# A change to a kernel

A Trainium2 kernel in raw Bass. Each change is traced through the code before it is run; then its result is given, and at the end why.

## The inputs

From the reference program:

~~~python
kernel_name = 'mk_vit_tower_cls_d1_tok_img768_r4_59e121'
~~~

The reference program's inputs, by name, type and shape:

~~~text
x: float32 [4, 3, 512, 192]
cls_tok: float32 [1, 1, 192]
L0_tok_freq_bands: float32 [6]
L0_tok_W: float32 [192, 6912]
L0_attn_norm1_w: float32 [192]
L0_attn_norm2_w: float32 [192]
L0_attn_wq: float32 [192, 512]
L0_attn_wk: float32 [192, 512]
L0_attn_wv: float32 [192, 192]
L0_attn_wo: float32 [192, 192]
L0_attn_bo: float32 [192]
L0_attn_u_param: float32 [8, 64]
L0_attn_v_param: float32 [8, 64]
L0_attn_w_pos: float32 [8, 64, 32]
L0_attn_w1: float32 [192, 384]
L0_attn_b1: float32 [384]
L0_attn_w2: float32 [384, 192]
L0_attn_b2: float32 [192]
L0_ffn_W1_w: float32 [192, 576]
L0_ffn_W1_b: float32 [576]
L0_ffn_W2_w: float32 [192, 192]
L0_ffn_W2_b: float32 [192]
L0_ffn_r_w: float32 [192, 8]
L0_ffn_r_b: float32 [8]
L0_ffn_fc_w: float32 [8, 192, 768]
L0_ffn_fc_b: float32 [8, 768]
L0_ffn_proj_w: float32 [8, 768, 192]
L0_ffn_proj_b: float32 [8, 192]
L0_ffn_ln1_w: float32 [192]
L0_ffn_ln1_b: float32 [192]
L0_ffn_ln2_w: float32 [192]
L0_ffn_ln2_b: float32 [192]
~~~

## The kernel

This version passes the check below. Parts that the changes do not touch are left out, as marked.

~~~python
from contextlib import ExitStack
import math
import numpy as np
import concourse.bass as bass
from concourse import mybir
ALU = mybir.AluOpType
ACT = mybir.ActivationFunctionType
AX = mybir.AxisListType
F32 = mybir.dt.float32
F32R = mybir.dt.float32r
BF16 = mybir.dt.bfloat16
U32 = mybir.dt.uint32
I32 = mybir.dt.int32
B = 4
N = 512
L = N + 1
D = 192
DC = D // 2
BANDS = 6
XK = 3 * D
PADL = L + 1
HALF = PADL // 2
PADX = PADL + 2
WINS = 2 * B
TOK = B * PADL
TILE = 112
TILES = [(t * TILE, min(TILE, L - t * TILE)) for t in range(5)]
NT = len(TILES)
WROWS = 112
H1, DK1, DV1, NPOS = 8, 64, 24, 32
REACH = 256
CHUNK, CHUNKS = 171, 3
POSW = (CHUNK - 1) * (CHUNKS - 1) + CHUNK
H2, DH2 = 12, 16
G4 = 4
VW = 32
FF1 = 2 * D
EXPERTS, TOPK, HID = 8, 2, 4 * D
HC = HID // 128
NO_SIGN = 0x7FFFFFFF
TWO_PI = 6.283185307179586
EPS = 1e-5
BIG = 1e30
GROUPS = [(c0, 2, f) for c0 in (0, 2) for f in range(BANDS)] + [(4, 1, j) for j in range(BANDS // 2)]
UNITS = [(c0 + i, f) for c0, n, f in GROUPS for i in range(n)]
NE = len(GROUPS)
NU = len(UNITS)
BLOCKS = ((0, 128), (128, 64))
class Shared:
# ... lines 50 to 55 stand in the diff
    x_in, w_in = [sem(f"x_in{c}") for c in range(5)], [sem(f"w_in{g}") for g in range(NE)]
    raw_in = [sem(f"raw_in{g}") for g in range(NE)]
    freq_in, ident_in, cls_in, zeroed = sem("freq_in"), sem("ident_in"), sem("cls_in"), sem("zeroed")
    consts_set, edges_set = sem("consts_set"), sem("edges_set")
    rounded, turn_done, aturn_done = sem("rounded"), sem("turn_done"), sem("aturn_done")
    sin_done, cos_done, feat_free, passed = sem("sin_done"), sem("cos_done"), sem("feat_free"), sem("turns_passed")
    w_hi, w_lo, hi_done, lo_done = sem("w_hi"), sem("w_lo"), sem("hi_done"), sem("feat_lo")
    pairs = [g for g in range(NE) if GROUPS[g][1] == 2]
    NPAIR = len(pairs)
    sums_done, tokens_done, stated, aggregated = sem("sums_done"), sem("tokens_done"), sem("stated"), sem("aggregated")
    rooted, inverted, y_ready, h1_ready = sem("rooted"), sem("inverted"), sem("y_ready"), sem("h1_ready")
    h1_flipped, h1_out, kept = sem("h1_flipped"), sem("h1_out"), sem("kept")
    cls_stated, cls_rooted, cls_rows, cls_flipped, cls_cols_set, cls_set = (
        sem("cls_stated"), sem("cls_rooted"), sem("cls_rows"), sem("cls_flipped"), sem("cls_cols_set"), sem("cls_set"))
    attn_in, merge_in, merged, merged_out = sem("attn_in"), sem("merge_in"), sem("merged"), sem("merged_out")
    rows_in, base_set = sem("rows_in"), sem("base_set")
    h1_hi, x_first_in, attn_raw_in, attn_hi, attn_lo, merged_hi = (
        sem("h1_hi"), sem("x_first_in"), sem("attn_raw_in"), sem("attn_hi"), sem("attn_lo"), sem("merged_hi"))
    last_group = [max(g for g, (c0, n, _) in enumerate(GROUPS) if c0 <= c < c0 + n) for c in range(5)]
    first_unit = [sum(n for _, n, _ in GROUPS[:g]) for g in range(NE)]
    with ExitStack() as ctx:
        sb = lambda n, sh, dt=F32: ctx.enter_context(nc.sbuf_tensor(n, sh, dt))
        sb("place_rest", [128, 12 * 2 * D - 3 * PADX])
        place = s.place
        raw = place[:, :].rearrange("p (g j n) -> p g j n", g=NPAIR, j=2)
        raw_q, raw_k = (place[:, 2 * H1 * DK1 * i:2 * H1 * DK1 * (i + 1)].rearrange("p (c n) -> p c n", c=2) for i in range(2))
        raw_v = place[:, 4 * H1 * DK1:4 * H1 * DK1 + 2 * H1 * DV1].rearrange("p (c n) -> p c n", c=2)
        x = sb("x", [128, 5, N])
        w = sb("w", [128, 2 * NE, D])
        h1x, h1_stored = s.h1x, s.h1_stored
        feat = sb("feat", [128, NF, 2, 2, N])
        w_parts = sb("w_parts", [128, NPAIR, 2, 2, D], F32R)
        parts = sb("parts", [128, NF, 2, 2, N], F32R)
        near = sb("near", [128, NF, 2, N], I32)
        turn = sb("turn", [128, NF, 2, N])
# ... lines 91 to 112 left out
        def _(sp):
# ... lines 114 to 116 left out
            for g in range(NE):
# ... lines 118 to 124 left out
                if g == 1:
                    sp.dma_start(s.ident[:, :], s.d["ident"]).then_inc(ident_in, 16)
# ... lines 127 to 172 left out
        def _(pool):
# ... lines 174 to 184 left out
        def _(dve):
            dve.memset(half_pi[:, :], TWO_PI / 4).then_inc(consts_set, 1)
            dve.memset(eps[:, 0:1], EPS).then_inc(consts_set, 1)
            dve.memset(eps[:, 1:2], EPS * EPS).then_inc(consts_set, 1)
# ... lines 189 to 292 left out
            def cls_norm():
# ... lines 294 to 296 left out
                for k, row in enumerate((s.y_cls[:, :], cls_row[:, 1, :])):
# ... lines 298 to 347 left out
        def _(act):
# ... lines 349 to 371 left out
            def take_h1(i):
                act.wait_ge(h1_stored, i * 16 + 16)
                for c, (_, rows) in enumerate(BLOCKS):
# ... lines 375 to 380 left out
            act.wait_ge(consts_set, 3)
# ... lines 382 to 411 left out
        def _(pe):
# ... lines 413 to 455 left out
            def turn_over(i, src, out, ready, flipped, free, freed):
                pe.wait_ge(free, freed)
                for c, (c0, rows) in enumerate(BLOCKS):
                    for m in range(4):
                        if c == 0:
                            pe.wait_ge(ready, i * 4 + m + 1)
                        mm = pe.transpose(out[c][0:rows, 128 * m:128 * m + 128], src[:, m, c0:c0 + rows], s.ident[:, :])
# ... lines 463 to 466 left out
                for g in range(NE - NF, NE):
                    pe.wait_ge(sin_done, b * NE + g + 1)
                    pe.wait_ge(cos_done, b * NE + g + 1)
                for m in range(4):
                    for g in range(NE - NF, NE):
                        for j in range(2):
                            mm = pe.matmul(sums[m][:, 0:D], feat[:, g % NF, j, 0, 128 * m:128 * m + 128], w[:, 2 * g + j, :],
                                           start=False, stop=g == NE - 1 and j == 1)
                    mm.then_inc(sums_done, 1)
            def image(b, first, last=False):
                for g in range(NE - NF if last else NE):
                    group(b, g, first)
                    if not first and g == 6:
                        turn_h1(b - 1)
                    if first and g == 10:
                        pe.wait_ge(ident_in, 16)
                        pe.wait_ge(cls_rows, 2)
                        for c, (c0, rows) in enumerate(BLOCKS):
                            mm = pe.transpose(cls_flip[0:rows, c:c + 1], cls_row[:, 1, c0:c0 + rows], s.ident[0:1, 0:1])
                        mm.then_inc(cls_flipped, 1)
            image(0, True)
            pe.wait_ge(cls_cols_set, 2)
            with pe.Fori(1, B - 1) as b:
                image(b, False)
            image(B - 1, False, last=True)
            last_groups(B - 1)
            pe.wait_ge(merge_in, 48)
            pe.wait_ge(tokens_done, 4 * B)
            for c in range(2):
                for h in range(H1):
                    pe.matmul(s.bank[c][:, NPOS * h:NPOS * h + NPOS], wqT[:, h, c, :], wpos[:, h, :], start=True, stop=True)
            for h in range(H1):
                r = NPOS * (h % G4)
                mm = pe.matmul(s.bank[2][r:r + NPOS, h // G4:h // G4 + 1], wpos[:, h, :], vT[:, h:h + 1], start=True, stop=True,
# ... lines 501 to 506 stand in the diff
    LAG = 4
    LATE = 3
    RT, MR, TT = 4, 5, LATE + 1
    SLOTS = G4 + 1
    FIRST_SUM = G4 * NT + LATE
    SUMMING = {FIRST_SUM: (0, 1), FIRST_SUM + 1: (2, 3), FIRST_SUM + 2: (4,), FIRST_SUM + 3: (5, 6), FIRST_SUM + 4: (7, 8, 9)}
    SUMMED = {NT: 0, 2 * NT: 1}
    score_pair = lambda g: g % 2
    slot = lambda h: h if h < SLOTS else h - SLOTS
    by_vector = lambda g: g in (4, 6, 8) or g > AHEAD + 2 and g % 2 == 1
    vector_parts = lambda n: sum(by_vector(g) for g in range(n))
    scalar_parts = lambda n: n - vector_parts(n)
    RING = s.RING
    sem = lambda n: s.sem(f"a_{n}")
    (table_set, image_in, made, hi_done, prod_free, repeated_h, repeated_l, part1, rest1, part2, part3, stacked) = (
        sem("table_set"), sem("image_in"), sem("made"), sem("hi_done"),
        sem("prod_free"), sem("repeated_h"), sem("repeated_l"), sem("part1"), sem("rest1"), sem("part2"), sem("part3"),
        [sem(f"stacked{i}") for i in range(2)])
    (pos_done, pos_out_a, pos_out_d, scores_done, biased, exp_done, flipped, put_a, put_d) = (
        sem("pos_done"), sem("pos_out_a"), sem("pos_out_d"), sem("scores_done"), sem("biased"), sem("exp_done"),
        sem("flipped"), sem("put_a"), sem("put_d"))
    passed, cls_kept = sem("passed"), sem("cls_kept")
    stored, bias_in = [sem(f"stored{i}") for i in range(RING)], [sem(f"bias_in{i}") for i in range(MR)]
    (total_inv, weighed, values_done, values_out, wo_done, image_done, pad_set) = (
        sem("total_inv"), sem("weighed"), sem("values_done"), sem("values_out"), sem("wo_done"), sem("image_done"),
        sem("pad_set"))
    PRODS = [("p", 0), ("p", 1), ("q", 0), ("k", 0), ("v", (0, 1)), ("v", (2, 3)), ("v", (4,))] + [
        (k, p) for p in range(1, H1 // 2) for k in "qk"]
    EARLY = 4
    EARLY_TILES = {NG - 10: 0, NG - 7: 1, NG - 4: 2}
    LAST_EARLY = EARLY - 1
    early_pair = lambda n, first: (3, 1, 0, 2)[n] if first else 2
    late_pair = lambda n: (3, 1, 0, 3, 1, 0, 1, 2, 3)[n - EARLY]
    last_late = lambda n, pair: max([m for m in range(EARLY, n) if late_pair(m) == pair], default=None)
    BEHIND = ((5, 0), (5, 1), (6, 0), (7, 0), (7, 1), (8, 0), (8, 1), (9, 0), (9, 1), (10, 0))
    after_product = lambda n, w: [g for g, place in enumerate(BEHIND) if place == (n, w)]
    NP = len(PRODS)
    first_parts = lambda n: sum({"v": 0, "p": 1}.get(kind, 2) for kind, _ in PRODS[:n])
    NHI = first_parts(NP)
    with ExitStack() as ctx:
# ... lines 547 to 573 left out
        def _(sp):
# ... lines 575 to 620 left out
        def _(pool):
# ... lines 622 to 649 left out
        def _(pe):
            def product(i, n, pair, between=lambda w: None, windows=(0, 1)):
                kind, p = PRODS[n]
                wt = {"p": wqpos, "q": wq, "k": wk, "v": wv}[kind]
                for w in windows:
                    out = pairs[pair][w]
                    if kind != "v" or w < len(p):
                        for t, (weight, c, part) in enumerate(((0, 0, 0), (0, 0, 1), (1, 0, 0), (0, 1, 2), (1, 1, 2))):
# ... lines 658 to 666 left out
            def image(b, more):
# ... lines 668 to 675 left out
                def position(g):
                    h, t = divmod(g, NT)
                    i0, r = TILES[t]
                    if g == 0:
                        pe.wait_ge(prod_free, b * NP + EARLY)
                    else:
                        wait_position_out(g)
                    if g == AHEAD:
                        pe.wait_ge(prod_free, b * NP + last_late(NP, 2) + 1)
# ... lines 685 to 690 left out
                def score(g):
                    h, t = divmod(g, NT)
                    i0, r = TILES[t]
                    if g < 2:
                        pe.wait_ge(prod_free, b * NP + last_late(NP, score_pair(g)) + 1)
# ... lines 696 to 705 left out
                def flip(g):
                    i0, r = TILES[g % NT]
                    pe.wait_ge(weighed, b * NG + g + 1)
                    if g == 0:
                        pe.wait_ge(prod_free, (b + 1) * NP)
                    for jb in range(NT):
                        if g >= 1 and jb in (0, 3):
                            pe.wait_ge(put_d if jb else put_a, b * NG + g)
                        mm = pe.transpose(pairs[3][jb // 3][0:TILE, TILE * (jb % 3):TILE * (jb % 3) + r],
                                          scores[0:r, g % TT, TILE * jb:TILE * jb + TILE], s.ident[0:r, 0:r])
                    mm.then_inc(flipped, 1)
                def values(hg, w, jb, tiles):
# ... lines 718 to 726 left out
                    for k in range(G4):
                        h = hg * G4 + k
                        mm = pe.matmul(out[VW * k:VW * k + VW, 0:HALF], v[0:rows, jb, VW * h:VW * h + VW],
                                       probsT[0:rows, slot(h), jb, w * HALF:w * HALF + HALF],
                                       start=jb == 0, stop=jb == NT - 1, skip_group_check=True)
# ... lines 732 to 740 left out
                def late_product(n):
                    if n == EARLY:
                        pe.wait_ge(prod_free, EARLY)
# ... lines 744 to 747 left out
                    else:
                        pe.wait_ge(prod_free, b * NP + last_late(n, late_pair(n)) + 1)
# ... lines 750 to 753 left out
                def early_product(n, w):
                    if w == 0 and n:
                        pe.wait_ge(prod_free, b * NP + NP + n)
                    elif w == 0:
                        pe.wait_ge(image_in, b * 16 + 16)
                        wait_position_out(NG)
                    elif n == 0:
                        pe.wait_ge(values_out, b * 4 + 2)
                    product(b + 1, n, early_pair(n, False), windows=(w,))
                for n in range(EARLY, NP):
                    late_product(n)
                for g in range(NG):
                    score(g)
                    if g >= LATE:
                        flip(g - LATE)
                    if g + AHEAD < NG:
                        position(g + AHEAD)
                    for n in SUMMING.get(g, ()):
                        values(0, n // NT, n % NT, G4 * NT)
                    for w in range(2):
                        if more and g - w in EARLY_TILES:
                            early_product(EARLY_TILES[g - w], w)
                if more:
                    early_product(LAST_EARLY, 0)
                flip(NG - 3)
                if more:
                    early_product(LAST_EARLY, 1)
                flip(NG - 2)
                for jb in range(NT):
                    values(1, 0, jb, NG - 2)
                flip(NG - 1)
                project(0)
                for jb in range(NT):
                    values(1, 1, jb, NG)
                project(1)
# ... lines 789 to 797 stand in the diff
            def take(i, n, pair, heads=(0, 1)):
                kind, p = PRODS[n]
                whole = psum2(pair)
                if kind == "v":
                    return
                act.wait_ge(made, i * NP + n + 1)
                if kind == "p":
                    if not isinstance(i, int):
                        act.wait_ge(stacked[p], 16 * 3 * G4 * i)
                    act.activation(halves(parts[:, p, 0, :]), whole, ACT.Identity, bias=s.v_cols[:, p:p + 1]).then_inc(hi_done, 1)
                    return
                for e in heads:
                    h = 2 * p + e
                    dst, src = (q if kind == "q" else kh)[0:DK1, h, 0:PADL], whole[DK1 * e:DK1 * e + DK1]
                    if kind == "q":
                        act.activation(halves(dst), src, ACT.Identity, bias=s.u_cols[DK1 * e:DK1 * e + DK1, h:h + 1]).then_inc(hi_done, 1)
                    else:
                        act.copy(halves(dst), src).then_inc(hi_done, 1)
            def repeat(i, n):
                kind, p = PRODS[n]
                if kind == "k":
                    for e in range(2):
                        h = 2 * p + e
                        act.wait_ge(hi_done, i * NHI + first_parts(n) + e + 1)
                        act.copy(kh[DK1:128, h, 0:PADL], kh[0:DK1, h, 0:PADL].bitcast(F32)).then_inc(repeated_h, 1)
            def second_part(i, p):
                act.wait_ge(rest1, i * 2 + p + 1)
                act.copy(parts[:, p, 1, :], rest[:, :]).then_inc(part2, 1)
            def image(b, more):
                def position_out(g):
                    act.wait_ge(pos_done, b * NG + g + 1)
                    if g >= RT:
                        x = (g - RT) % RING
                        act.wait_ge(stored[x], 16 * (b * (NG // RING) + (g - RT) // RING + 1))
                    act.copy(*position_row(g)).then_inc(pos_out_a, 1)
# ... lines 833 to 896 left out
            act.activation(s.idle[:, :], s.ident[:, 0:1], ACT.Sqrt)
        @block.vector
        def _(dve):
            dve.tensor_copy(table[:, :], s.raw_table).then_inc(table_set, 1)
            dve.wait_ge(pad_set, 7)
            def take(i, n, pair):
# ... lines 903 to 905 left out
                if kind == "v":
                    for w, t in enumerate(p):
# ... lines 908 to 910 left out
                    out.then_inc(prod_free, 1)
                elif kind == "p":
# ... lines 913 to 920 left out
                    dve.sem_inc(prod_free, 1)
                else:
# ... lines 923 to 935 left out
                    if kind == "q":
                        out.then_inc(prod_free, 1)
                        return
                    dve.wait_ge(s.lo_done, i * H1 + 2 * p + 2)
                    dve.sem_inc(prod_free, 1)
# ... lines 941 to 1021 left out
class GlobalNorm:
    def __init__(self, nc, s, ctx, tag, weight, bias):
        sem = lambda n: s.sem(f"{tag}_{n}")
        sb = lambda n, sh: ctx.enter_context(nc.sbuf_tensor(f"{tag}_{n}", sh, F32))
# ... lines 1026 to 1035 left out
    def tensor(self, pe):
        for c, (_, n) in enumerate(BLOCKS):
# ... lines 1038 to 1040 left out
        for c, (_, n) in enumerate(BLOCKS):
# ... lines 1042 to 1068 left out
def tail_phase(nc, s):
    sem = lambda n: s.sem(f"t_{n}")
    norm2_in, rows_in, chan_in, late_in, h_in = sem("norm2_in"), sem("rows_in"), sem("chan_in"), sem("late_in"), [sem(f"h_in{b}") for b in range(B)]
    consts_set, based, cls_based = sem("consts_set"), sem("based"), sem("cls_based")
# ... lines 1073 to 1084 left out
    c_made, c_out, c_squared, c_rooted, c_inverted, c_scaled, c_flipped1, c_x_hi, c_x_lo = (
        sem("c_made"), sem("c_out"), sem("c_squared"), sem("c_rooted"), sem("c_inverted"), sem("c_scaled"), sem("c_flipped1"),
        sem("c_x_hi"), sem("c_x_lo"))
    c_up_done, c_gelu_done, c_hidden_hi, c_hidden_lo, c_down_done, c_added, c_stated, c_rooted4, c_inverted4, c_z_ready, c_flipped2, c_z_out = (
        sem("c_up_done"), sem("c_gelu_done"), sem("c_hidden_hi"), sem("c_hidden_lo"), sem("c_down_done"), sem("c_added"),
        sem("c_stated"), sem("c_rooted4"), sem("c_inverted4"), sem("c_z_ready"), sem("c_flipped2"), sem("c_z_out"))
    stated, aggregated = sem("stated"), sem("aggregated")
    MC, DA = FF1 // 128, D + 1
    TERMS = ((0, 0), (0, 1), (1, 0))
    SCALE = -1.0 / float(np.sqrt(np.float32(L)))
    block_rows = lambda k: slice(DC * k, DC * k + DC + k)
    with ExitStack() as ctx:
        sb = lambda n, sh, dt=F32: ctx.enter_context(nc.sbuf_tensor(f"t_{n}", sh, dt))
        w1, w2 = s.m_w1[0:DC + 1], s.m_w2
        w1_parts, w2_parts = sb("w1_parts", [DC + 1, 2, 2, FF1], F32R), sb("w2_parts", [128, 2, MC, D], F32R)
# ... lines 1100 to 1103 left out
        whole, hidden = sb("whole", [128, 2, MC, N // 2]), sb("hidden", [128, 2, 2, MC, N // 2], F32R)
# ... lines 1105 to 1118 left out
        c_x = sb("c_x", [DC + 1, 2, 2, B], F32R)
        c_whole, c_hidden = sb("c_whole", [128, MC, B]), sb("c_hidden", [128, 2, MC, B], F32R)
# ... lines 1121 to 1124 left out
        UP, DOWN, CHAIN, P0, P1 = (0, 1), 2, 3, (4, 5), (6, 7)
        CHAINS = (3, 2, 0, 1)
        flip_pair = lambda b, c: P0 if b >= 2 and c else P1
        bank = s.bank
        block = ctx.enter_context(nc.Block(no_gpsimd_drain=True))
        @block.sync
        def _(sp):
# ... lines 1132 to 1151 left out
        def _(pool):
            consts = ((eps[:, :], EPS), (ones_row[:, :], 1.0), (x[DC:DC + 1, :, 0].bitcast(F32), 1.0), (x[DC:DC + 1, :, 1].bitcast(F32), 0.0),
                      (c_x[DC:DC + 1, 0].bitcast(F32), 1.0), (c_x[DC:DC + 1, 1].bitcast(F32), 0.0),
# ... lines 1155 to 1157 left out
            for n, (ap, value) in enumerate(consts):
                if n == 6:
                    pool.wait_ge(c_out, 1)
                    pool.wait_ge(rows_in, 32)
                    pool.tensor_tensor(s.h_cls[:, :], s.h_cls[:, :], c_y[:, :], ALU.add).then_inc(cls_based, 1)
                    pool.wait_ge(cls_based, 1)
                    pool.tensor_tensor(s.h_cls[:, :], s.h_cls[:, :], b2_rows[0:B, :], ALU.add).then_inc(cls_based, 1)
                    pool.wait_ge(cls_based, 2)
                pool.memset(ap, value).then_inc(consts_set, 1)
                pool.wait_ge(consts_set, n + 1)
        @block.tensor
        def _(pe):
            def cls_project():
                for hg in range(2):
                    pe.matmul(bank[DOWN][0:B, 0:D], s.on_cls[:, hg, :], s.wo[:, hg, :], start=hg == 0, stop=False)
                pe.wait_ge(consts_set, 2)
                pe.matmul(bank[DOWN][0:B, 0:D], ones_row[:, :], s.y_cls[:, :], start=False, stop=True).then_inc(c_made, 1)
            def flip1(b):
                for c in range(2):
                    for m in range(4):
                        if c == 0:
                            pe.wait_ge(scaled, b * 4 + m + 1)
                        mm = pe.transpose(bank[P0[c]][0:DC, 128 * m:128 * m + 128], yn[:, m, DC * c:DC * c + DC], s.ident[:, :])
                    mm.then_inc(flipped1, 1)
            def cls_flip1():
                pe.wait_ge(c_scaled, 1)
                for c in range(2):
                    mm = pe.transpose(bank[CHAIN][0:DC, B * c:B * c + B], c_yn[:, DC * c:DC * c + DC], s.ident[0:B, 0:B])
                mm.then_inc(c_flipped1, 1)
            def up(b, w):
                n = 2 * b + w
                pe.wait_ge(x_lo, b * 2 + 2)
                for m in range(MC):
                    if n * MC + m >= 2:
                        pe.wait_ge(gelu_done, n * MC + m - 1)
                    for t, (pw, px) in enumerate(TERMS):
                        for c in range(2):
# ... lines 1195 to 1213 stand in the diff
                                           start=m == t == 0, stop=m == MC - 1 and t == 2)
                mm.then_inc(down_done, 1)
            def cls_down():
                pe.wait_ge(c_hidden_lo, 1)
                for m in range(MC):
                    for t, (ph, pw) in enumerate(TERMS):
                        mm = pe.matmul(bank[CHAIN][0:B, 0:D], c_hidden[:, ph, m, :], w2_parts[:, pw, m, :], start=m == t == 0,
                                       stop=m == MC - 1 and t == 2)
                mm.then_inc(c_down_done, 1)
            def cls_flip2():
                pe.wait_ge(c_z_ready, 1)
                for c, (c0, n) in enumerate(BLOCKS):
                    mm = pe.transpose(bank[CHAIN][0:n, B * c:B * c + B], c_z[:, c0:c0 + n], s.ident[0:B, 0:B])
                mm.then_inc(c_flipped2, 1)
            def gram_of(b):
                pe.wait_ge(z_ready, b * 4 + 4)
                for k in range(2):
                    out = bank[CHAINS[b]][0:DC + k, DA * k:DA * k + DA]
                    for m in range(4):
                        pe.matmul(out, z_tok[:, b, m, block_rows(k)], z_tok[:, b, m, :], start=m == 0, stop=False)
                    mm = pe.matmul(out, c_mask[:, b, block_rows(k)], c_z[:, :], start=False, stop=True)
                mm.then_inc(gram_done, 1)
            def flip2(b):
                pe.wait_ge(z_ready, b * 4 + 4)
                for c, (c0, n) in enumerate(BLOCKS):
                    for m in range(4):
                        mm = pe.transpose(bank[P1[c]][0:n, 128 * m:128 * m + 128], z_tok[:, b, m, c0:c0 + n], s.ident[:, :])
                    mm.then_inc(flipped2, 1)
            def keys_of(b):
                pe.wait_ge(gram_out, b + 1)
                for i in range(2):
                    for k in range(2):
                        mm = pe.matmul(bank[CHAINS[b]][0:DC + i, D * i:D * i + D], gram[0:DC + k, b % 2, k, block_rows(i)], cw1[0:DC + k, k, D:2 * D],
                                       start=k == 0, stop=k == 1)
# ... lines 1248 to 1255 left out
            def turn(b):
                for c in range(2):
                    pe.wait_ge(weighed, b * 2 + c + 1)
                    mm = pe.transpose(bank[CHAINS[b]][0:DC, DC * c:DC * c + DC], weights[:, b % 2, c, :], s.ident[0:DC, 0:DC])
# ... lines 1260 to 1266 left out
                                  start=True, stop=True)
                for c in range(2):
                    mm = pe.matmul(out[0:DC, 2 * D + c:2 * D + c + 1], weightsT[:, b % 2, c, :], cwvT[:, c, 256:257], start=True, stop=True)
                mm.then_inc(mixed, 1)
            def mixed_values(b, c):
                pe.wait_ge(mixed_out, b + 1)
                pe.wait_ge(z_out_a, b + 1)
                pe.wait_ge(z_out_d, b + 1)
                if b or c:
                    pe.wait_ge(o_out, 2 * b + c)
                for w in range(2):
                    for k in range(2):
                        mm = pe.matmul(bank[P0[w]][0:DC, 0:HALF], mix[:, b % 2, k, c, :], zT[:, k, b, HALF * w:HALF * w + HALF],
                                       start=k == 0, stop=k == 1)
                mm.then_inc(o_done, 1)
            def flip3(b, c):
                pe.wait_ge(loaded[b], 32)
                pair = flip_pair(b, c)
                if b < 2 and c:
                    pe.wait_ge(flipped_out_a, b + 1)
                elif b in (1, 2) and not c:
                    pe.wait_ge(flipped_out_d, b)
                elif b == 2:
                    pe.wait_ge(o_out, 2 * B)
                elif b == 3:
                    pe.wait_ge((flipped_out_a, flipped_out_d)[c], b)
                for m in range(4):
                    pe.transpose(bank[pair[m // 2]][0:DC, 128 * (m % 2):128 * (m % 2) + 128], rows[:, b, m, DC * c:DC * c + DC], s.ident[:, :])
                pe.transpose(bank[pair[1]][0:DC, 256:257], last_row[:, b, DC * c:DC * c + DC], s.ident[0:1, 0:1]).then_inc(flipped3, 1)
            def result(b, c, pair):
                pe.wait_ge(flipped_out_a, b + 1)
                pe.wait_ge(flipped_out_d, b + 1)
                for w in range(2):
                    for k in range(2):
                        mm = pe.matmul(bank[pair[w]][:, 0:HALF], cw2[:, k, 128 * c:128 * c + 128], o[:, b % 2, k, w * HALF:w * HALF + HALF],
# ... lines 1302 to 1318 stand in the diff
            pe.wait_ge(c_gelu_done, 1)
            cls_down()
            pe.wait_ge(x_lo, 4)
            flip1(2)
            up(1, 1)
            pe.wait_ge(added_h, 2)
            down(1, 0)
            up(2, 0)
            pe.wait_ge(added_h, 3)
            down(1, 1)
            pe.wait_ge(x_lo, 6)
            flip1(3)
            up(2, 1)
            pe.wait_ge(added_h, 4)
            down(2, 0)
            up(3, 0)
            pe.wait_ge(added_h, 5)
            down(2, 1)
            up(3, 1)
            pe.wait_ge(added_h, 6)
            down(3, 0)
# ... lines 1340 to 1347 stand in the diff
            pe.wait_ge(z_out_a, 1)
            pe.wait_ge(z_out_d, 1)
            flip2(1)
            keys_of(0)
            pe.wait_ge(added_h, 2 * B)
            gram_of(1)
            gates_of(0)
            pe.wait_ge(z_out_a, 2)
            pe.wait_ge(z_out_d, 2)
            flip2(2)
            keys_of(1)
            pe.wait_ge(gelu_done, 2 * B * MC)
            gram_of(2)
            turn(0)
            gates_of(1)
            mix_of(0)
            keys_of(2)
            pe.wait_ge(x_lo, 2 * B)
            mixed_values(0, 0)
            pe.wait_ge(z_out_a, 3)
            pe.wait_ge(z_out_d, 3)
            flip2(3)
            turn(1)
            mixed_values(0, 1)
            mix_of(1)
            gram_of(3)
            mixed_values(1, 0)
            gates_of(2)
            keys_of(3)
            mixed_values(1, 1)
            turn(2)
            pe.wait_ge(z_out_a, 4)
            pe.wait_ge(z_out_d, 4)
            flip3(0, 0)
            mix_of(2)
            flip3(0, 1)
            mixed_values(2, 0)
            gates_of(3)
            pe.wait_ge(consts_set, 11)
            result(0, 0, (2, 3))
            mixed_values(2, 1)
            turn(3)
            pe.wait_ge(added, 1)
            result(0, 1, (2, 3))
            mix_of(3)
            flip3(1, 0)
            mixed_values(3, 0)
            flip3(1, 1)
            mixed_values(3, 1)
            pe.wait_ge(added, 2)
# ... lines 1398 to 1403 stand in the diff
            flip3(3, 1)
            pe.wait_ge(added, 3)
            result(2, 0, (2, 3))
            pe.wait_ge(added, 4)
            result(2, 1, (0, 1))
            pe.wait_ge(added, 5)
            result(3, 0, (2, 3))
            pe.wait_ge(added, 6)
            result(3, 1, (0, 1))
        @block.scalar
        def _(act):
            def square(b, into):
                for m in range(4):
                    act.activation(into[:, m, 0:D], s.y[:, b, m, :], ACT.Square, accum_out=ssq[:, b, m:m + 1]).then_inc(squared_a, 1)
            def take_roots(b0, b1):
                act.activation(root[:, b0:b1, :], ssq[:, b0:b1, :], ACT.Sqrt, bias=eps[:, :], scale=1.0 / D).then_inc(rooted, 1)
            def split_x(b):
                for c in range(2):
                    act.wait_ge(flipped1, b * 2 + c + 1)
                    if b >= 2:
                        act.wait_ge(up_done, (b - 1) * 2 * MC)
                    act.activation(x[0:DC, b % 2, 0, c, :], bank[P0[c]][0:DC, :], ACT.Copy, scale=norm2[:, c:c + 1]).then_inc(x_hi, 1)
            def gelu(b, w):
                n = 2 * b + w
                if n >= 2:
                    act.wait_ge(hidden_lo, n - 1)
                for m in range(MC):
                    act.wait_ge(up_done, n * MC + m + 1)
                    act.activation(whole[:, w, m, :], bank[UP[(n * MC + m) % 2]][:, 0:N // 2], ACT.Gelu).then_inc(gelu_done, 1)
                act.wait_ge(gelu_done, (n + 1) * MC)
                if n >= 2:
                    act.wait_ge(down_done, n - 1)
                act.copy(hidden[:, w, 0], whole[:, w]).then_inc(hidden_hi, 1)
            def take_roots4(b0, b1):
# ... lines 1438 to 1471 left out
            act.wait_ge(consts_set, 1)
# ... lines 1473 to 1479 left out
            act.copy(w1_parts[:, 0], w1).then_inc(w_hi, 1)
# ... lines 1481 to 1488 left out
            for c in range(2):
                act.activation(c_x[0:DC, 0, c, :], bank[CHAIN][0:DC, B * c:B * c + B], ACT.Copy, scale=norm2[:, c:c + 1]).then_inc(c_x_hi, 1)
# ... lines 1491 to 1493 left out
            act.wait_ge(c_up_done, 1)
            act.activation(c_whole[:, :, :], bank[CHAIN][:, 0:MC * B].rearrange("p (m n) -> p m n", m=MC), ACT.Gelu).then_inc(c_gelu_done, 1)
# ... lines 1496 to 1538 left out
        def _(dve):
# ... lines 1540 to 1637 left out
            dve.tensor_tensor(w1_parts[:, 1], w1, w1_parts[:, 0].bitcast(F32), ALU.subtract).then_inc(w_lo, 1)
# ... lines 1639 to 1644 left out
            for c in range(2):
                dve.wait_ge(c_x_hi, 2)
                dve.scalar_tensor_tensor(out=c_x[0:DC, 1, c, :], in0=bank[CHAIN][0:DC, B * c:B * c + B], scalar=norm2[:, c:c + 1],
                                         in1=c_x[0:DC, 0, c, :].bitcast(F32), op0=ALU.mult, op1=ALU.subtract).then_inc(c_x_lo, 1)
# ... lines 1649 to 1662 left out
            dve.tensor_tensor(s.h_cls[:, :], bank[CHAIN][0:B, 0:D], s.h_cls[:, :], ALU.add).then_inc(c_added, 1)
# ... lines 1664 to 1681 left out
            dve.wait_ge(consts_set, 8)
# ... lines 1683 to 1690 left out
            for b in range(B):
                masked_row = dve.tensor_scalar(c_mask[:, b, :], c_z[:, :], s.ident[0:B, b:b + 1], None, ALU.mult)
            masked_row.then_inc(c_z_out, 1)
            dve.wait_ge(c_flipped2, 1)
            dve.wait_ge(consts_set, 10)
            dve.tensor_copy(zT[:, 0, :, 0:1], bank[CHAIN][:, 0:B].unsqueeze(2))
            dve.tensor_copy(zT[0:64, 1, :, 0:1], bank[CHAIN][0:64, B:2 * B].unsqueeze(2)).then_inc(c_z_out, 1)
# ... lines 1698 to 1720 left out
            dve.wait_ge(consts_set, 15)
# ... lines 1722 to 1743 left out
def experts_phase(nc, s):
# ... lines 1745 to 1762 left out
    TERMS = ((0, 0), (0, 1), (1, 0))
    UP, OUT = ((0, 1), (2, 3)), ((4, 5), (6, 7))
# ... lines 1765 to 1769 left out
    with ExitStack() as ctx:
# ... lines 1771 to 1790 left out
        def _(sp):
            def expert(b, k):
                return sp.value_load(index[0:1, b * 8 + k:b * 8 + k + 1], min_val=0, max_val=EXPERTS - 1)
            def load(p):
                b, k = divmod(p, TOPK)
                e = expert(b, k)
                if p >= TOPK:
                    sp.wait_ge(w_lo, 3 * (p - TOPK + 1))
                for part, cols in enumerate(HALVES):
                    sp.dma_start(fc[:, k, :, cols], s.d["e_fc"][bass.ds(e, 1), :, :, cols].rearrange("e p c n -> (e p) c n")).then_inc(fc_in[k][part], 16)
                if b == 0:
                    sp.dma_start(fb[:, b, k], s.d["e_fcb"][bass.ds(e, 1)].rearrange("e p c -> (e p) c")).then_inc(fb_first_in[k], 16)
                sp.dma_start(proj[:, k], s.d["e_proj"][bass.ds(e, 1)].rearrange("e p c n -> (e p) c n")).then_inc(proj_in[k], 16)
            sp.wait_ge(indexed, 1)
            for k in range(TOPK):
                load(k)
            sp.wait_ge(indexed, B)
            for b in range(B):
                for k in range(TOPK):
                    e = expert(b, k)
                    sp.dma_start(pb[:, b, k], s.d["e_pb"][bass.ds(e, 1)].rearrange("e p c -> (e p) c")).then_inc(bias_in, 16)
                    if b:
                        sp.dma_start(fb[:, b, k], s.d["e_fcb"][bass.ds(e, 1)].rearrange("e p c -> (e p) c")).then_inc(fb_in, 16)
            for p in range(TOPK, PASSES):
                load(p)
        @block.gpsimd
        def _(pool):
            pool.memset(x[:, :, :, :, PADL:PADL + 2].bitcast(F32), 0.0).then_inc(set_done, 1)
            pool.wait_ge(set_done, 1)
            pool.memset(hidden[:, :, :, PADL:PADL + 2].bitcast(F32), 0.0).then_inc(set_done, 1)
            pool.wait_ge(set_done, 2)
            pool.memset(ones[:, :], 1.0).then_inc(set_done, 1)
            pool.wait_ge(set_done, 3)
        @block.tensor
        def _(pe):
            norm.tensor(pe)
            pe.wait_ge(averaged, 2)
            for b in range(B):
                for c, (_, n) in enumerate(BLOCKS):
# ... lines 1830 to 1835 stand in the diff
                pe.matmul(s.bank[OUT[1][1]][:, 0:8 * B], ones[:, :], both_exps[:, 1, :, :].rearrange("p b n -> p (b n)"), start=True, stop=True).then_inc(spread, 1)
            def up(n):
                b, k, m = split(n)
                if n % (TOPK * HC) == 0:
                    pe.wait_ge(x_hi, 3 * b + 3)
                    pe.wait_ge(x_lo, b + 1)
                if n == 0:
                    pe.wait_ge(block_lo, 1)
                elif n == 1 or m in (0, HC // 2):
                    pe.wait_ge(w_lo, 3 * (n // HC) + 1 + m // (HC // 2))
                if n >= 2:
                    pe.wait_ge(gelu_done, n - 1)
                cols = slice(128 * m, 128 * m + 128)
                for w in range(2):
                    out, tokens = s.bank[UP[n % 2][w]][:, 0:WIDE], slice(w * HALF, w * HALF + WIDE)
                    for t, (pw, px) in enumerate(TERMS):
                        pe.matmul(out, fc_parts[:, k, pw, cols], x[:, b % 2, px, 0, tokens], start=t == 0, stop=False)
                    for px in range(2):
                        mm = pe.matmul(out, fc_stack[:, k, cols], x[:, b % 2, px, 1, tokens], start=False, stop=px == 1)
                mm.then_inc(up_done, 1)
            def down(n, windows=(0, 1)):
                b, k, m = split(n)
                if m == 0:
                    pe.wait_ge(w_lo, 3 * (n // HC) + 3)
                    if n:
                        pe.wait_ge(added, 3 * (n // HC))
                pe.wait_ge(hidden_lo, n + 1)
                for w in windows:
                    tokens = slice(w * HALF, w * HALF + WIDE)
                    for t, (pw, ph) in enumerate(TERMS):
                        pe.matmul(s.bank[OUT[0][w]][:, 0:WIDE], proj_parts[:, k, pw, m, :], hidden[:, ph, m, tokens],
                                  start=m == t == 0, stop=m == HC - 1 and t == 2)
                    for ph in range(2):
                        mm = pe.matmul(s.bank[OUT[1][w]][:, 0:WIDE], proj_stack[:, k, m, :], hidden[:, ph, m, tokens],
                                       start=m == ph == 0, stop=m == HC - 1 and ph == 1)
# ... lines 1871 to 1885 left out
        def _(act):
# ... lines 1887 to 1953 left out
        def _(dve):
# ... lines 1955 to 1977 left out
            def add_biases(b):
                dve.wait_ge(x_lo, b + 1)
                dve.wait_ge(x_hi, 3 * b + 3)
                for c, (_, n) in enumerate(BLOCKS):
# ... lines 1982 to 1987 left out
            def add_out(p):
# ... lines 1989 to 1991 left out
                for i, (c, rows) in enumerate(((0, slice(0, 128)), (1, slice(0, 64)), (1, slice(64, 128)))):
# ... lines 1993 to 2001 left out
            def finish_half(w):
# ... lines 2003 to 2007 left out
                for i, (c, rows) in enumerate(((1, slice(0, 64)), (0, slice(0, 128)), (1, slice(64, 128)))):
# ... lines 2009 to 2018 left out
                if w:
                    for c, (_, n) in enumerate(BLOCKS):
# ... lines 2021 to 2035 left out
            for i, values in enumerate((score, top)):
# ... lines 2037 to 2079 left out
                if k == TOPK - 1:
                    statistics(b, 0)
                    statistics(b, 1)
            dve.wait_ge(aggregated, 2 * B)
def output_phase(nc, s):
    sem = lambda n: s.sem(f"o_{n}")
    normed_a, normed_d, flipped, cls_flipped, summed, cls_summed, stored = (
        sem("normed_a"), sem("normed_d"), sem("flipped"), sem("cls_flipped"), sem("summed"), sem("cls_summed"), sem("stored"))
    BANKS, BANK0, CLS = 5, 3, 2
    with ExitStack() as ctx:
        norm = GlobalNorm(nc, s, ctx, "g2", s.ln2_w, s.ln2_b)
        block = ctx.enter_context(nc.Block(no_gpsimd_drain=True))
        where = [(b, w) for b in range(B) for w in range(2)]
        def store(queue, which):
            for n in which:
                b, w = where[n]
                queue.wait_ge(summed, n + 1)
                i0 = 1 + 256 * w
                queue.dma_start(s.out[b, i0:i0 + 256, :].rearrange("(m p) d -> p m d", p=128), s.h[:, b, 2 * w:2 * w + 2, :]).then_inc(stored, 16)
        @block.vector
        def _(dve):
            norm.vector(dve)
            def normalize(b):
                dve.tensor_scalar(s.yT[0:64, 1, b, :], s.yT[0:64, 1, b, :], norm.scale[0:64, 1:2], norm.shift[0:64, 1:2],
                                  ALU.mult, ALU.add).then_inc(normed_d, 1)
            normalize(0)
            for n, (b, w) in enumerate(where):
                if w == 0 and b + 1 < B:
                    normalize(b + 1)
                dve.wait_ge(flipped, n + 1)
                h = s.h[:, b, 2 * w:2 * w + 2, :]
                dve.tensor_tensor(h, s.bank[BANK0 + n % BANKS][:, 0:2 * D].rearrange("p (m n) -> p m n", m=2), h, ALU.add).then_inc(summed, 1)
            dve.wait_ge(cls_flipped, 1)
            dve.tensor_tensor(s.h_cls[:, :], s.bank[CLS][0:B, 0:D], s.h_cls[:, :], ALU.add).then_inc(cls_summed, 1)
# ... lines 2114 to 2119 stand in the diff
                if n >= BANKS:
                    pe.wait_ge(summed, n - BANKS + 1)
                for i in range(2):
                    i0 = 1 + 256 * w + 128 * i
                    for c, (c0, _) in enumerate(BLOCKS):
                        mm = pe.transpose(s.bank[BANK0 + n % BANKS][:, D * i + c0:D * i + c0 + 128], s.yT[:, c, b, i0:i0 + 128], s.ident[:, :])
                mm.then_inc(flipped, 1)
            for c, (c0, rows) in enumerate(BLOCKS):
                mm = pe.transpose(s.bank[CLS][0:B, c0:c0 + rows], s.yT[0:rows, c, :, 0:1].rearrange("p b n -> p (b n)"), s.ident[0:rows, 0:rows])
            mm.then_inc(cls_flipped, 1)
        @block.scalar
        def _(act):
            norm.scalar(act)
            act.wait_ge(norm.shifted, 1)
            for b in range(B):
                act.activation(s.yT[:, 0, b, :], s.yT[:, 0, b, :], ACT.Identity, bias=norm.shift[:, 0:1],
                               scale=norm.scale[:, 0:1]).then_inc(normed_a, 1)
            store(act, range(1, 2 * B, 2))
        @block.sync
        def _(sp):
            store(sp, range(0, 2 * B, 2))
            sp.wait_ge(cls_summed, 1)
            sp.dma_start(s.out[:, 0, :], s.h_cls[:, :]).then_inc(stored, 16)
            sp.wait_ge(stored, 16 * (2 * B + 1))
def program(nc, d):
    with ExitStack() as ctx:
        s = Shared()
        s.d, s.out = d, d["out"]
        sb = lambda n, sh, dt=F32: ctx.enter_context(nc.sbuf_tensor(n, sh, dt))
        in_use = []
        def semaphore(name):
            in_use.append(nc.alloc_semaphore(name=name))
            return in_use[-1]
        def free_semaphores():
# ... lines 2154 to 2157 left out
        s.psum = ctx.enter_context(nc.psum_tensor("psum", [128, 8, 512], F32))
        s.bank = [s.psum[:, i, :] for i in range(8)]
        s.ident = sb("ident", [128, 128])
# ... lines 2161 to 2189 left out
def position_table():
# ... lines 2191 to 2200 left out
    for c, k in enumerate(starts):
        t[:, :, (CHUNK - 1) * c:(CHUNK - 1) * c + CHUNK] = whole[:, k:k + CHUNK]
    return t.reshape(3 * NPOS, POSW + 1)
def layouts(i):
# ... lines 2205 to 2216 left out
    for u, (c, f) in enumerate(UNITS):
# ... lines 2218 to 2276 left out
    a["ident"] = np.eye(128, dtype=f32)
# ... lines 2278 to 2290 left out
~~~

## The check

Each version is built for the chip and then run in the instruction-level simulator with its race detector on. The run must end, and the outputs must be finite and agree with the reference within bounds. A version can fail by a data race, a semaphore race, a deadlock, NaN or inf, wrong values, a read of memory that it has not written, or a refusal by the build. The simulator fills memory that was never written with NaN and refuses most reads of bytes that still belong to an earlier tile.

## Change 1, to the kernel above

~~~diff
--- before.py
+++ after.py
@@ -50,6 +50,9 @@
     pass
 def stand_alone(eng, passed):
     eng.sem_inc(passed, 1)
+def keep_warm(pe, s, bank, n):
+    for _ in range(n):
+        pe.matmul(s.bank[bank][:, 384:512], s.ident[:, :], s.ident[:, :], start=True, stop=True, skip_group_check=True)
 def embed_phase(nc, s):
     NF = 3
     sem = s.sem
@@ -501,6 +504,7 @@
                                skip_group_check=True)
             mm.then_inc(merged, 1)
             turn_h1(B - 1)
+            keep_warm(pe, s, 7, 6)
 def attention_phase(nc, s):
     NG = H1 * NT
     AHEAD = 10
@@ -789,9 +793,11 @@
             for n in range(EARLY):
                 product(0, n, early_pair(n, True))
             pe.sem_inc(image_done, 2)
+            keep_warm(pe, s, 7, 14)
             with pe.Fori(0, B - 1) as b:
                 image(b, True)
             image(B - 1, False)
+            keep_warm(pe, s, 4, 8)
             pe.wait_ge(image_done, 2 * (B + 1))
         @block.scalar
         def _(act):
@@ -1195,19 +1201,22 @@
                             mm = pe.matmul(bank[UP[(n * MC + m) % 2]][:, 0:N // 2], w1_parts[0:DC + c, pw, c, 128 * m:128 * m + 128],
                                            x[0:DC + c, b % 2, px, c, N // 2 * w:N // 2 * w + N // 2], start=t == c == 0, stop=t == 2 and c == 1)
                     mm.then_inc(up_done, 1)
-            def cls_up():
-                pe.wait_ge(c_x_lo, 2)
-                pe.wait_ge(consts_set, 6)
-                for m in range(MC):
-                    for t, (pw, px) in enumerate(TERMS):
-                        for c in range(2):
-                            mm = pe.matmul(bank[CHAIN][:, B * m:B * m + B], w1_parts[0:DC + c, pw, c, 128 * m:128 * m + 128],
-                                           c_x[0:DC + c, px, c, :], start=t == c == 0, stop=t == 2 and c == 1)
-                mm.then_inc(c_up_done, 1)
+            def cls_up(m):
+                if m == 0:
+                    pe.wait_ge(c_x_lo, 2)
+                    pe.wait_ge(consts_set, 6)
+                for t, (pw, px) in enumerate(TERMS):
+                    for c in range(2):
+                        mm = pe.matmul(bank[CHAIN][:, B * m:B * m + B], w1_parts[0:DC + c, pw, c, 128 * m:128 * m + 128],
+                                       c_x[0:DC + c, px, c, :], start=t == c == 0, stop=t == 2 and c == 1)
+                if m == MC - 1:
+                    mm.then_inc(c_up_done, 1)
             def down(b, w):
                 n = 2 * b + w
                 pe.wait_ge(hidden_lo, n + 1)
                 for j in range(2):
+                    if n == 0 and j:
+                        cls_up(1)
                     for m in range(MC):
                         for t, (ph, pw) in enumerate(TERMS):
                             mm = pe.matmul(bank[DOWN][:, D * j:D * j + D], hidden[:, w, ph, m, 128 * j:128 * j + 128], w2_parts[:, pw, m, :],
@@ -1302,17 +1311,20 @@
                                        start=k == 0, stop=k == 1)
                 mm.then_inc(out_done, 1)
             cls_project()
+            keep_warm(pe, s, 7, 6)
             flip1(0)
             cls_flip1()
+            keep_warm(pe, s, 7, 8)
             pe.wait_ge(w_lo, 1)
             pe.wait_ge(consts_set, 4)
             up(0, 0)
             flip1(1)
             up(0, 1)
-            cls_up()
+            cls_up(0)
             pe.wait_ge(w_lo, 2)
             pe.wait_ge(c_out, 1)
             down(0, 0)
+            cls_up(2)
             up(1, 0)
             pe.wait_ge(added_h, 1)
             down(0, 1)
@@ -1340,8 +1352,10 @@
             pe.wait_ge(added_h, 7)
             down(3, 1)
             pe.wait_ge(c_added, 1)
+            keep_warm(pe, s, 0, 2)
             cls_flip2()
             flip2(0)
+            keep_warm(pe, s, 0, 4)
             pe.wait_ge(chan_in, 16 * 5)
             pe.wait_ge(c_z_out, 2)
             gram_of(0)
@@ -1398,6 +1412,7 @@
             result(1, 0, (2, 3))
             pe.wait_ge(mixed_out, 4)
             result(1, 1, (0, 1))
+            keep_warm(pe, s, 0, 8)
             flip3(2, 0)
             flip3(2, 1)
             flip3(3, 0)
@@ -1830,6 +1845,7 @@
                     mm = pe.matmul(s.bank[2][0:1, EXPERTS * b:EXPERTS * b + EXPERTS], mean[0:n, c, b:b + 1], s.e_rw[0:n, c, :],
                                    start=c == 0, stop=c == 1)
             mm.then_inc(scores_done, 1)
+            keep_warm(pe, s, 5, 16)
             def spread_gates():
                 pe.wait_ge(set_done, 3)
                 pe.wait_ge(gated, 1)
@@ -2114,6 +2130,7 @@
         @block.tensor
         def _(pe):
             norm.tensor(pe)
+            keep_warm(pe, s, 0, 5)
             for n, (b, w) in enumerate(where):
                 pe.wait_ge(normed_a, b + 1)
                 pe.wait_ge(normed_d, b + 1)
~~~

### Trace

1. Hunks in order.
 - `keep_warm(pe, s, bank, n)`: n matmuls of `s.ident` by itself into columns 384:512 of one bank, `start=True, stop=True`, no wait and no increment.
 - Embed, after `turn_h1(B - 1)`: bank 7, 6 times.
 - Attention: bank 7, 14 times after the first products; bank 4, 8 times after the last image.
 - Tail: `cls_up` becomes `cls_up(m)`. Trips 0, 1, 2 sit after `up(0, 1)`, inside `down(0, 0)` before j = 1, and after `down(0, 0)`. Bank CHAIN = 3, semaphores `c_x_lo`, `consts_set`, `c_up_done`.
 - Tail warmers: bank 7 (6, then 8), bank 0 (2, then 4), and bank 0 (8) after `result(1, 1, (0, 1))`.
 - Experts: bank 5, 16 times. Output: bank 0, 5 times.

2. Is the new operand legal? `s.ident` is `sb("ident", [128, 128])` in F32, so stationary and moving are 128 by 128. The output is 128 fp32 columns ending at 512, the end of one 2 KiB bank. It is loaded by `sp.dma_start(s.ident...).then_inc(ident_in, 16)`, and the tensor queue waits `pe.wait_ge(ident_in, 16)` in `image(0, True)` at g == 10, before every call. The bytes are written before the first read.

3. What does `start=True` do to neighbours? The Trainium skill's PSUM page says the first matmul of a group clears the written-bits over the whole bank, not just its columns. A warmer therefore hurts any accumulation group still open in its bank. It also matters which other engine touches that bank: the same page says a tensor write and another engine's access to one bank and quadrant collide even at disjoint columns. Columns 384:512 alone protect nothing.

4. Embed and attention. Which banks `turn_h1` and `cls_flip` use, which banks make up `pairs`, and where `project(1)` writes stand on left-out lines. Whether banks 7 and 4 are free there cannot be settled from the print.

5. `cls_up` split. Old order: `up(0, 1)`, `cls_up()`, `wait w_lo 2`, `wait c_out 1`, `down(0, 0)`. New: trip 0 waits `c_x_lo` 2 and `consts_set` 6, then writes bank 3 columns 0:4. Trip 1 writes 4:8 between the j = 0 and j = 1 groups of `down(0, 0)`, trip 2 writes 8:12. Each trip opens with start at t == c == 0 and closes at t == 2, c == 1. The bits cleared by trip 1 belong to trip 0's finished group, whose data stay. `down` writes bank DOWN = 2, so its groups are not touched, and j = 0 has stopped before trip 1 begins.

6. Does anybody read bank 3 between the trips? The Gelu over `bank[CHAIN][:, 0:MC * B]` follows `act.wait_ge(c_up_done, 1)`, and that increment is now on trip m == MC - 1 = 2. The transposed class rows in bank 3 are last read by the vector queue for `c_x_lo`, which trip 0 waits for at 2. Closed.

7. Could the later `c_up_done` lock the queues? It now needs `w_lo` 2, `c_out` 1 and `hidden_lo` 1. The scalar queue waits for `c_up_done` after three unseen lines. `up(0, 1)` at m = 2 waits `gelu_done` 3 + 2 - 1 = 4, which is in `gelu(0, 1)`, so `gelu(0, 0)` and its `hidden_hi` come before that wait on the scalar queue. Where the vector queue issues `hidden_lo` 1 and `w_lo` 2 relative to its class work is left out. No printed line makes a cycle.

8. Tail, bank 7 warmers. `cls_project` writes bank 2, `flip1` writes banks 4 and 5, `cls_flip1` bank 3. Bank 7 is first used in this phase by `flip2(0)` through P1, much later on the same tensor queue. No printed reader of bank 7 is alive in the tail's opening.

9. Tail, bank 0 with 2 and 4. Bank 0 is UP[0]. The last `up(3, 1)` has indices 21, 22, 23, so bank 0 is last written at 22 and read by that Gelu. Before the warmer, `down(3, 1)` has waited `hidden_lo` 8. That follows `hidden_hi` 8, before which the scalar queue waits `gelu_done` (7 + 1) * 3 = 24. All Gelu reads are finished. The next user of bank 0 is `gram_of(2)` (CHAINS[2] = 0), later on the tensor queue. These two calls are ordered.

10. Tail, bank 0 with 8. The printed sequence is `pe.wait_ge(mixed_out, 4)`, `result(1, 1, (0, 1))`, `keep_warm(pe, s, 0, 8)`, `flip3(2, 0)`. In `result`, w = 0 writes `bank[pair[0]][:, 0:HALF]`, bank 0 columns 0:257; w = 1 writes bank 1; then `mm.then_inc(out_done, 1)`. This is the fourth result, so `out_done` reaches 4 and the consumer may start reading bank 0.

11. Does something hold the warmer back until that read is over? Its own matmuls carry no wait. Waits ahead of it: `added` 2 before `result(1, 0)`, `mixed_out` 4 before `result(1, 1)`. Results run (0,0)=1, (0,1)=2, (1,0)=3, (1,1)=4, so the release of banks 0 and 1 by the fourth result is `added` 4. The first wait of that size is `pe.wait_ge(added, 4)`, which comes after the warmer and guards `result(2, 1, (0, 1))`, the next proper use of these banks. `added` 3 likewise comes after it. Within `result(1, 1)`, the flipped waits are `flipped_out_a` and `flipped_out_d` 2, which concern `o`, not bank 0.

12. So the consumer's read of bank 0, on partitions 0 to 127, is allowed from `out_done` 4, while eight tensor writes to partitions 0 to 127 of the same bank follow immediately with nothing between. The consumer's exact instruction is left out. That it reads the pair in PSUM follows from `result` having no other exit and from the `added` waits that release the banks. Columns 0:257 against 384:512 do not overlap, so values would survive in bytes, but by step 3 the bank and quadrants coincide and the engines differ. The passing code keeps engines apart by bank elsewhere: the vector queue waits `c_x_hi` 2, both scalar reads of bank 3, before reading that bank at all.

13. Experts and output, briefly. Bank 5 is OUT[0][1], written first by `down`, after the warmer on the same queue; the scores lie in bank 2. In the output phase the transposes use banks 3 to 7 and 2. Which bank `norm.tensor` leaves for its readers is left out, so bank 0 there stays unsettled.

14. Weighing. Certain from the lines is the bank 0 warmer after `result(1, 1, (0, 1))`: the tensor write and the reader of the fourth result are unordered, a PSUM bank conflict on any schedule seen by a detector that follows ordering. The unsettled sites could add further conflicts of the same kind. No shape, uninitialised read or closed cycle shows. The forecast is a data race; the doubt is that the columns are disjoint.

Verdict before the run: it fails with a data race (chance of passing: 14 in 100).

### Result

The version failed with a data race.

~~~text
PsumBankConflict: PSUM bank conflict (core 0): PE WRITE(psum) and the earlier Activation READ(psum) both use PSUM bank 7, partitions 0-31, and nothing orders them: the earlier instruction is Activation instruction #203 and engine PE is only synchronized with Activation instructions through #202.
Prior Instruction I-5931 : ACT Activation wait:S[a_made]>=1 out=[dt.bfloat16@a_parts_set:[[3084, 128], [1, 514]]] in=[dt.float32@psum_set+3072:[[4096, 128], [512, 2], [1, 257]], dt.float32@v_cols_set:[[2, 128], [1, 1]], 1, 0] func=ActivationFunctionType.Identity  update:S[a_hi_done]++1
Current Instruction I-3988 :  PE Matmult out=[dt.float32@psum_set+3968:[[4096, 128], [1, 128]]] in=[dt.float32@ident_set:[[128, 128], [1, 128]], dt.float32@ident_set:[[128, 128], [1, 128]]] start_tensor_calc=True stop_tensor_calc=True tile_size=(128, 128) tile_position=(0, 0) 
~~~

## Why change 1 failed

Another version passed the same check. Against the failing version:

~~~diff
--- before.py
+++ after.py
@@ -504,7 +504,7 @@
                                skip_group_check=True)
             mm.then_inc(merged, 1)
             turn_h1(B - 1)
-            keep_warm(pe, s, 7, 6)
+            keep_warm(pe, s, 3, 6)
 def attention_phase(nc, s):
     NG = H1 * NT
     AHEAD = 10
@@ -793,7 +793,8 @@
             for n in range(EARLY):
                 product(0, n, early_pair(n, True))
             pe.sem_inc(image_done, 2)
-            keep_warm(pe, s, 7, 14)
+            pe.wait_ge(prod_free, 1)
+            keep_warm(pe, s, 7, 16)
             with pe.Fori(0, B - 1) as b:
                 image(b, True)
             image(B - 1, False)
@@ -1412,7 +1413,6 @@
             result(1, 0, (2, 3))
             pe.wait_ge(mixed_out, 4)
             result(1, 1, (0, 1))
-            keep_warm(pe, s, 0, 8)
             flip3(2, 0)
             flip3(2, 1)
             flip3(3, 0)
~~~

The fault is `keep_warm(pe, s, 7, 14)` in the attention phase, issued straight after the four first products with no wait. `early_pair` gives those products pairs 3, 1, 0, 2, so product 0, `("p", 0)`, fills pair 3. In the message the reader starts at `psum_set+3072`, which is 6 × 512, and takes 2 runs of 257 columns 512 apart: banks 6 and 7. The warmer writes at 3968 = 7 × 512 + 384, also bank 7. The reader is `take`'s `ACT.Identity` with `bias=s.v_cols`, held by `act.wait_ge(made, ...)` (`a_made>=1`). No printed line between product 0 and the warmer waits for that read, and the message says that nothing orders the two. Disjoint columns do not help.

In the kernel before the change, the next printed tensor writes stood behind `pe.wait_ge(prod_free, EARLY)`, so reuse waited.

The repair's `pe.wait_ge(prod_free, 1)` puts the warmer behind the vector's `dve.sem_inc(prod_free, 1)` for product 0. That is a real ordering, though the vector lines before the increment are left out.

The rule comes from the message and from the Trainium skill's PSUM page: a tensor write against a ScalarE read of one bank and quadrant collides at any columns. By the same page, two such accesses that overlap in time on a chip raise an error, and the read mostly returns wrong data; that is not run.

The trace in hindsight. The outcome was reached by another site than the message names: step 3's rule is the right one, but steps 10 to 12 applied it to the tail. Step 4, "Whether banks 7 and 4 are free there cannot be settled from the print", is false for the attention call on bank 7: four products into four distinct pairs make eight windows of 258 columns, and a 512-column bank holds only one such window, so they occupy all eight banks and an unguarded warmer hits one that no printed wait shows to have been read. Step 14 says "Certain from the lines is the bank 0 warmer", and step 12 says that the reader's instruction is left out; the message names attention, earlier, which neither confirms nor refutes the tail site. The passing version drops that bank 0 call and moves the embed call from bank 7 to bank 3; whether the bank 0 call would have failed by itself is not run. The bank 4 call and the experts and output warmers stand unchanged in a version that passed.

To carry over. When filler matmuls are added after work on the same queue, list which PSUM banks that work has just filled and find the wait that proves another engine has finished reading the chosen bank; unused columns do not protect it.
